# A change to a kernel

A Trainium2 kernel in Tile for eight cores. Each change is traced through the code before it is run; then its result is given, and at the end why.

## The reference

~~~python
import numpy as np
import jax
import jax.numpy as jnp
def _softmax(x, axis=-1):
    return jax.nn.softmax(x, axis=axis)
def _gelu(x):
    return jax.nn.gelu(x, approximate=True)
def _silu(x):
    return jax.nn.silu(x)
def _sigmoid(x):
    return jax.nn.sigmoid(x)
def _layernorm(x, axis=-1, eps=1e-05):
    m = jnp.mean(x, axis=axis, keepdims=True)
    v = jnp.var(x, axis=axis, keepdims=True)
    return (x - m) / jnp.sqrt(v + eps)
def _scatter_add(tgt, idx, src, axis=0):
    return tgt.at[idx].add(src)
def _segment_sum(src, seg, n):
    return jax.ops.segment_sum(src, seg, n)
kernel_name = 'mk_adaln_ffn_d1_seqx_r8_f84b39'
def setup_float32(seed: int=0):
    np.random.seed(seed)
    _w = jnp.asarray
    def _rec_inputs():
        import jax
        import jax.numpy as jnp
        _rk = jax.random.key(0)
        x = -8.015e-05 + 0.9999 * jax.random.normal(jax.random.fold_in(_rk, 1), (16, 128, 256), jnp.float32)
        _lenS = 128 - jax.random.randint(jax.random.fold_in(_rk, 7), (16,), 0, max(1, 128 // 4) + 1, jnp.int32)
        _lenS2 = 128 - jax.random.randint(jax.random.fold_in(_rk, 8), (16,), 0, max(1, 128 // 4) + 1, jnp.int32)
        cond_1024 = 0.00191187 + 0.999416 * jax.random.normal(jax.random.fold_in(_rk, 11), (16, 128), jnp.float32)
        return (x, cond_1024)
    x, cond_1024 = _rec_inputs()
    def _L0_cond_setup():
        import jax, jax.numpy as jnp
        import numpy as np
        B, N, V_DIM, Q_DIM = (32, 100, 256, 128)
        key = jax.random.key(0)
        k1, k2, k3, k4 = jax.random.split(key, 4)
        v = jax.random.normal(k1, (B, N, V_DIM), dtype=jnp.float32)
        q = jax.random.normal(k2, (B, Q_DIM), dtype=jnp.float32)
        W3 = jax.random.normal(k3, (Q_DIM, V_DIM), dtype=jnp.float32) * (1.0 / np.sqrt(Q_DIM))
        b3 = jnp.zeros((V_DIM,), dtype=jnp.float32)
        W2 = jax.random.normal(k4, (V_DIM, V_DIM), dtype=jnp.float32) * (1.0 / np.sqrt(V_DIM))
        b2 = jnp.zeros((V_DIM,), dtype=jnp.float32)
        return {'v': v, 'q': q, 'W3': W3, 'b3': b3, 'W2': W2, 'b2': b2}
    _L0_cond_all = _L0_cond_setup()
    _L0_cond_in = {k: v for k, v in _L0_cond_all.items() if k in ('W3', 'b3', 'W2', 'b2')}
    del _L0_cond_all
    def _L0_ffn_setup():
        import jax, jax.numpy as jnp
        import numpy as np
        EPS = 1e-05
        def _act_quant(x):
            scale = 127.0 / jnp.clip(jnp.max(jnp.abs(x), axis=-1, keepdims=True), EPS)
            return jnp.clip(jnp.round(x * scale), -128.0, 127.0) / scale
        def _weight_quant(w):
            scale = 1.0 / jnp.clip(jnp.mean(jnp.abs(w)), EPS)
            return jnp.clip(jnp.round(w * scale), -1.0, 1.0) / scale
        def _bitlinear(x, w):
            xq = x + jax.lax.stop_gradient(_act_quant(x) - x)
            wq = w + jax.lax.stop_gradient(_weight_quant(w) - w)
            return jnp.einsum('bsd,hd->bsh', xq, wq)
        key = jax.random.key(0)
        k1, k2, k3 = jax.random.split(key, 3)
        B, S, D, H = (4, 512, 256, 1024)
        x = jax.random.normal(k1, (B, S, D), dtype=jnp.float32)
        w1 = jax.random.normal(k2, (H, D), dtype=jnp.float32) * (1.0 / np.sqrt(D))
        w2 = jax.random.normal(k3, (D, H), dtype=jnp.float32) * (1.0 / np.sqrt(H))
        return {'x': x, 'w1': w1, 'w2': w2}
    _L0_ffn_all = _L0_ffn_setup()
    _L0_ffn_in = {k: v for k, v in _L0_ffn_all.items() if k in ('w1', 'w2')}
    del _L0_ffn_all
    return {'x': x, 'cond_1024': cond_1024, 'L0_cond_W3': _L0_cond_in['W3'], 'L0_cond_b3': _L0_cond_in['b3'], 'L0_cond_W2': _L0_cond_in['W2'], 'L0_cond_b2': _L0_cond_in['b2'], 'L0_ffn_w1': _L0_ffn_in['w1'], 'L0_ffn_w2': _L0_ffn_in['w2']}
def reference_float32(x, cond_1024, L0_cond_W3, L0_cond_b3, L0_cond_W2, L0_cond_b2, L0_ffn_w1, L0_ffn_w2):
    import jax
    import jax.numpy as jnp
    def _L0_cond_ref(v, q, W3, b3, W2, b2):
        import jax, jax.numpy as jnp
        import numpy as np
        B, N, V_DIM, Q_DIM = (32, 100, 256, 128)
        q_emb = jax.nn.relu(q @ W3 + b3)
        n = v.shape[1]
        v_sum = jnp.sum(v, axis=1, keepdims=True)
        x = (n * v + v_sum) * q_emb[:, None, :]
        return jax.nn.relu(x @ W2 + b2)
    def _L0_ffn_ref(x, w1, w2):
        import jax, jax.numpy as jnp
        import numpy as np
        EPS = 1e-05
        def _act_quant(x):
            scale = 127.0 / jnp.clip(jnp.max(jnp.abs(x), axis=-1, keepdims=True), EPS)
            return jnp.clip(jnp.round(x * scale), -128.0, 127.0) / scale
        def _weight_quant(w):
            scale = 1.0 / jnp.clip(jnp.mean(jnp.abs(w)), EPS)
            return jnp.clip(jnp.round(w * scale), -1.0, 1.0) / scale
        def _bitlinear(x, w):
            xq = x + jax.lax.stop_gradient(_act_quant(x) - x)
            wq = w + jax.lax.stop_gradient(_weight_quant(w) - w)
            return jnp.einsum('bsd,hd->bsh', xq, wq)
        h = _bitlinear(x, w1)
        h = jax.nn.gelu(h)
        return _bitlinear(h, w2)
    x = x + _L0_ffn_ref(_L0_cond_ref(x, cond_1024, L0_cond_W3, L0_cond_b3, L0_cond_W2, L0_cond_b2), L0_ffn_w1, L0_ffn_w2)
    return x
_drawn_inputs = setup_float32
def setup_float32(seed=0):
    import zlib
    import numpy as np
    out = dict(_drawn_inputs(seed))
    spreads = {'L0_cond_b3': (0.0, 0.1), 'L0_cond_b2': (0.0, 0.1)}
    factors = {}
    for name, (base, spread) in spreads.items():
        noise = np.random.default_rng([zlib.crc32(name.encode()), seed]).standard_normal(out[name].shape)
        drawn = base * np.exp(spread * noise) if base else spread * noise
        out[name] = jnp.asarray(drawn.astype(out[name].dtype))
    for name, factor in factors.items():
        out[name] = (out[name] * factor).astype(out[name].dtype)
    return out
def setup_inputs():
    return {k: jnp.asarray(v).astype(jnp.bfloat16) for k, v in setup_float32(0).items()}
def reference(**inputs):
    out = reference_float32(**{k: v.astype(jnp.float32) for k, v in inputs.items()})
    return jax.tree.map(lambda v: v.astype(jnp.bfloat16), out)
~~~

## The kernel

This version passes the check below.

~~~python
from concourse import bass, mybir
from concourse.libnrt import PhysicalAddress, logical_to_physical_core_id
from concourse.replica_groups import get_dma_mask_from_physical
F32 = mybir.dt.float32
BF = mybir.dt.bfloat16
FP16 = mybir.dt.float16
I16 = mybir.dt.int16
ALU = mybir.AluOpType
ACT = mybir.ActivationFunctionType
AX = mybir.AxisListType
ENG = mybir.EngineType
EPS = 1e-5
GROUPS = [list(range(8))]
SHARD = ("core_a", "core_b", "hbm")
def input_shard_spec():
    return {
        "x": (SHARD, None, None),
        "cond_1024": (SHARD, None),
        "L0_ffn_w1": (SHARD, None),
        "L0_ffn_w2": (None, SHARD),
    }
def kernel(tc, ins, outs):
    nc = tc.nc
    x, cond = ins["x"], ins["cond_1024"]
    W3, b3, W2, b2 = ins["L0_cond_W3"], ins["L0_cond_b3"], ins["L0_cond_W2"], ins["L0_cond_b2"]
    w1, w2 = ins["L0_ffn_w1"], ins["L0_ffn_w2"]
    out = outs[0]
    V, S, G, T, P = nc.vector, nc.scalar, nc.gpsimd, nc.tensor, nc.sync
    with (
        tc.tile_pool(name="sb", bufs=1) as sb,
        tc.tile_pool(name="ps", bufs=1, space=bass.MemoryType.PSUM) as ps,
    ):
        def sbt(shape, dt, name):
            return sb.tile(shape, dt, name=name)
        def bank(shape, dt, name, n):
            return ps.tile(shape, dt, name=name, tag=f"b{n}", bufs=1)
        recv1 = sbt([128, 8], F32, "recv1")
        recv2 = sbt([128, 8], F32, "recv2")
        w1r = [sbt([128, 8, 128], BF, f"w1r{n}") for n in range(2)]
        w1T = [sbt([128, 8, 128], BF, f"w1T{n}") for n in range(2)]
        w2T = sbt([128, 8, 256], BF, "w2T")
        every = [sbt([128, 8, 256], BF, f"every{t}") for t in range(2)]
        ov = out[:, :, :].rearrange("(r t) p d -> t p r d", t=2)
        with (
            tc.manual_schedule(engines={ENG.PE, ENG.Activation, ENG.DVE, ENG.Pool, ENG.SP}),
            tc.collective(
                replica_groups=GROUPS,
                shared_outs=[recv1[:], recv2[:], w1r[0][:], w1r[1][:], w2T[:], every[0][:], every[1][:]],
                sems=8,
            ) as cc,
        ):
            s_m1, s_m2, s_a, s_b, s_w2, *s_o = cc.sems
            w1s = sbt([128, 256], BF, "w1s")
            w2s = sbt([128, 2, 128], BF, "w2s")
            xs = sbt([128, 2, 256], BF, "xs")
            w2c = sbt([128, 2, 256], BF, "w2c")
            w3 = sbt([128, 256], BF, "w3")
            cT = sbt([128, 2], BF, "cT")
            b3T = sbt([128, 2], BF, "b3T")
            ones = sbt([128, 128], BF, "ones")
            V.memset(ones[:], 1.0)
            b2r = sbt([128, 256], BF, "b2r")
            V.memset(b2r[:], 0.0)
            P.dma_start(out=w1s[:], in_=w1[:, :])
            P.dma_start(out=xs[:], in_=x[:, :, :].rearrange("t p d -> p t d"))
            P.dma_start(out=w3[:], in_=W3[:, :])
            P.dma_start(out=cT[:], in_=cond[:, :].rearrange("t p -> p t"))
            P.dma_start(out=b3T[:], in_=b3[:].rearrange("(k p) -> p k", p=128))
            P.dma_start(out=b2r[0:1, :], in_=b2[:].rearrange("(a b) -> a b", a=1))
            P.dma_start(out=w2s[:], in_=w2[:, :].rearrange("(i p) h -> p i h", p=128))
            S.preload_act_table(ACT.Gelu_apprx_tanh)
            ident = sbt([128, 128], BF, "ident")
            G.affine_select(out=ident[:], in_=ones[:], compare_op=ALU.is_equal, fill=0.0,
                            base=0, pattern=[[-1, 128]], channel_multiplier=1)
            G.dma_start(out=w2c[:], in_=W2[:, :].rearrange("(k p) d -> p k d", p=128))
            onesN = sbt([128, 128], F32, "onesN")
            V.memset(onesN[:], 1.0 / 262144.0)
            floor = sbt([128, 8], F32, "floor")
            V.memset(floor[:, 0:7], -1.0)
            V.memset(floor[:, 7:8], EPS)
            frac = sbt([128, 5], F32, "frac")
            V.memset(frac[:, 0:4], 1.0)
            V.memset(frac[:, 4:5], 1.0 / 127.0)
            mm = sbt([128, 128], BF, "mm")
            V.tensor_scalar(mm[:], ident[:], 128.0, 1.0, ALU.mult, ALU.add)
            identh = sbt([128, 128], FP16, "identh")
            V.tensor_copy(identh[:], ident[:])
            dum = bank([128, 128], F32, "dum", 6)
            def bcast(dst, src, sem):
                cc.remote_dma_broadcast_einops(dst, src, remote_sem=sem, repeat="R p f -> S p R f")
            def warm(n):
                for _ in range(n):
                    T.matmul(dum[:, 0:128], lhsT=ones[:], rhs=ones[:], start=True, stop=True)
            acc1 = sbt([128, 1], F32, "acc1")
            acc2 = sbt([128, 1], F32, "acc2")
            V.tensor_reduce(acc1[:], w1s[:], AX.X, ALU.add, apply_absolute_value=True)
            cc.remote_dma_broadcast_einops(recv1[:].rearrange("p (r f) -> p r f", f=1), acc1[:], remote_sem=s_m1, repeat="R p f -> S p R f")
            cc.wait_inc(s_m1, 16, acquire=[recv1[:]])
            pw1 = [bank([128, 2, 64], BF, f"pw1{n}", 1 + n) for n in range(2)]
            px = [bank([128, 2, 128], F32, f"px{k}", 3 + k) for k in range(2)]
            pq = [bank([128, 2], F32, f"pq{k}", 5 + 2 * k) for k in range(2)]
            wo = [sbt([128, 2, 64], BF, f"wo{n}") for n in range(2)]
            warm(17)
            for n in range(2):
                for k in range(2):
                    T.transpose(pw1[n][:, k, :], w1s[n * 64:n * 64 + 64, k * 128:(k + 1) * 128],
                                ident[n * 64:n * 64 + 64, n * 64:n * 64 + 64])
            for n in (1, 0):
                S.activation(wo[n][:], pw1[n][:], ACT.Copy)
            bcast(w1r[0][:], wo[0][:].rearrange("p k h -> p (k h)"), s_a)
            cc.wait_inc(s_a, 16, acquire=[w1r[0][:]])
            bcast(w1r[1][:], wo[1][:].rearrange("p k h -> p (k h)"), s_b)
            cc.wait_inc(s_b, 16, acquire=[w1r[1][:]])
            warm(3)
            for t in range(2):
                for k in range(2):
                    T.matmul(px[k][:, t, :], lhsT=xs[:, t, k * 128:(k + 1) * 128], rhs=mm[:], start=True, stop=True)
            for k in range(2):
                T.matmul(pq[k][:], lhsT=w3[:, k * 128:(k + 1) * 128], rhs=cT[:], start=True, stop=True)
            warm(5)
            qe = [sbt([128, 2], F32, f"qe{k}") for k in range(2)]
            V.tensor_scalar(qe[0][:], pq[0][:], b3T[:, 0:1], 0.0, ALU.add, ALU.max)
            S.activation(qe[1][:], pq[1][:], ACT.Relu, bias=b3T[:, 1:2])
            xq = sbt([128, 2, 2, 128], BF, "xq")
            for t in range(2):
                V.tensor_scalar(xq[:, t, 0, :], px[0][:, t, :], qe[0][:, t:t + 1], None, ALU.mult)
                S.activation(xq[:, t, 1, :], px[1][:, t, :], ACT.Copy, scale=qe[1][:, t:t + 1])
            py = [bank([128, 256], F32, f"py{t}", 6 * t) for t in range(2)]
            pw2 = bank([128, 256], BF, "pw2", 2)
            p1 = bank([128, 2, 8], F32, "p1", 7)
            m1 = [sbt([128, 1], F32, f"m1{t}") for t in range(2)]
            r1 = [sbt([128, 1], F32, f"r1{t}") for t in range(2)]
            sc1 = [sbt([128, 1], F32, f"sc1{t}") for t in range(2)]
            yb = [sbt([128, 256], BF, f"yb{t}") for t in range(2)]
            yqT = sbt([128, 2, 2, 128], BF, "yqT")
            junk = [sbt([128, 256], BF, f"junk{t}") for t in range(2)]
            pyT = [bank([128, 2, 128], BF, f"pyT{t}", 3 + t) for t in range(2)]
            th = [sbt([128, 8], F32, f"th{i}") for i in range(2)]
            mean1, mean2 = th[0][:, 7:8], th[1][:, 7:8]
            rw = [sbt([128, 1], F32, f"rw{i}") for i in range(2)]
            wi = [sbt([128, 8, 128], I16, f"wi{n}") for n in range(2)]
            absw2 = sbt([128, 256], BF, "absw2")
            w2r = sbt([128, 256], BF, "w2r")
            w2i = sbt([128, 256], I16, "w2i")
            w2p = sbt([128, 256], BF, "w2p")
            def ymm(t):
                T.matmul(py[t][:], lhsT=ones[:], rhs=b2r[:], start=True, stop=False)
                for k in range(2):
                    T.matmul(py[t][:], lhsT=xq[:, t, k, :], rhs=w2c[:, k, :], start=False, stop=(k == 1))
            def wmean(i, recv):
                T.matmul(p1[:, i, :], lhsT=onesN[:], rhs=recv[:], start=True, stop=True)
            def wscan(i):
                V.tensor_tensor_scan(th[i][:], p1[:, i, :], floor[:], 0.0, ALU.add, ALU.max)
            def wrec(i):
                V.reciprocal(rw[i][:], th[i][:, 7:8])
            def kh(w, k):
                return w[:, :, k * 64:(k + 1) * 64]
            def yred(t):
                V.tensor_scalar(junk[t][:], py[t][:], 1.0 / 127.0, EPS / 127.0, ALU.mult, ALU.max, accum_out=m1[t][:])
            def ytr(t):
                for k in range(2):
                    T.transpose(pyT[t][:, k, :], yb[t][:, k * 128:(k + 1) * 128], ident[:])
            def yev(t):
                V.tensor_scalar(yqT[:, t, :, :], pyT[t][:], 128.0, 128.0, ALU.max, ALU.subtract)
            def yact(t):
                S.activation(yb[t][:], py[t][:], ACT.Copy, scale=r1[t][:], bias=128.0)
            T.matmul(py[0][:], lhsT=ones[:], rhs=b2r[:], start=True, stop=False)
            for k in range(2):
                T.matmul(py[0][:], lhsT=xq[:, 0, k, :], rhs=w2c[:, k, :], start=False, stop=(k == 1))
            wmean(0, recv1)
            ymm(1)
            S.activation(absw2[:], w2s[:].rearrange("p i h -> p (i h)"), ACT.Abs, accum_out=acc2[:])
            bcast(recv2[:].rearrange("p (r f) -> p r f", f=1), acc2[:], s_m2)
            cc.wait_inc(s_m2, 16, acquire=[recv2[:]])
            for i in range(2):
                T.transpose(pw2[:, i * 128:(i + 1) * 128], w2s[:, i, :], ident[:])
            dum = bank([128, 128], F32, "dum2", 5)
            warm(8)
            yred(0)
            wscan(0)
            V.reciprocal(r1[0][:], m1[0][:])
            wrec(0)
            yact(0)
            ytr(0)
            wmean(1, recv2)
            yred(1)
            V.tensor_scalar(kh(wi[0], 0), kh(w1r[0], 0), rw[0][:], 1.0, ALU.mult, ALU.min)
            V.tensor_tensor(sc1[0][:], m1[0][:], mean1, ALU.mult)
            V.reciprocal(r1[1][:], m1[1][:])
            V.tensor_scalar(kh(w1T[0], 0), kh(wi[0], 0), 1.0, -1.0, ALU.min, ALU.max)
            G.tensor_scalar(kh(wi[0], 1), kh(w1r[0], 1), rw[0][:], 0.0, ALU.mult, ALU.add)
            G.tensor_scalar(kh(wi[1], 0), kh(w1r[1], 0), rw[0][:], 0.0, ALU.mult, ALU.add)
            S.activation(kh(wi[1], 1), kh(w1r[1], 1), ACT.Copy, scale=rw[0][:])
            yact(1)
            S.activation(w2r[:], pw2[:], ACT.Copy)
            yev(0)
            V.tensor_scalar(kh(w1T[0], 1), kh(wi[0], 1), 1.0, -1.0, ALU.min, ALU.max)
            V.tensor_scalar(kh(w1T[1], 1), kh(wi[1], 1), 1.0, -1.0, ALU.min, ALU.max)
            wscan(1)
            V.tensor_scalar(kh(w1T[1], 0), kh(wi[1], 0), 1.0, -1.0, ALU.min, ALU.max)
            wrec(1)
            G.tensor_scalar(sc1[1][:], m1[1][:], mean1, 1.0, ALU.mult, ALU.mult)
            G.tensor_scalar(w2i[:], w2r[:], rw[1][:], 0.0, ALU.mult, ALU.add)
            g = [sbt([128, 8, 128], F32, f"g{t}") for t in range(2)]
            nm = (2, 5)
            m2 = [sbt([128, nm[t]], F32, f"m2{t}") for t in range(2)]
            s2 = [sbt([128, nm[t]], F32, f"s2{t}") for t in range(2)]
            r2 = [sbt([128, 1], F32, f"r2{t}") for t in range(2)]
            sc2 = [sbt([128, 1], F32, f"sc2{t}") for t in range(2)]
            hq = [sbt([128, 8, 128], FP16, f"hq{t}") for t in range(2)]
            hqT = [sbt([128, 8, 128], BF, f"hqT{t}") for t in range(2)]
            phb = {(0, 0): 1, (0, 1): 5, (1, 0): 6, (1, 1): 7}
            pob = {(0, 0): 2, (0, 1): 0, (1, 0): 6, (1, 1): 7}
            pT, po = {}, {}
            def ffn1(t, n):
                ph = bank([128, 8, 64], F32, f"ph{t}{n}", phb[t, n])
                for i, k in enumerate((n, 1 - n)):
                    T.matmul(ph[:], lhsT=yqT[:, t, k, :], rhs=w1T[n][:, :, k * 64:(k + 1) * 64], start=(i == 0), stop=(i == 1))
                S.activation(g[t][:, :, n * 64:(n + 1) * 64], ph[:], ACT.Gelu_apprx_tanh, scale=sc1[t][:])
            def hmax(t, n, i, a=0, b=8):
                V.tensor_reduce(m2[t][:, i:i + 1], g[t][:, a:b, n * 64:(n + 1) * 64], AX.XY, ALU.max, apply_absolute_value=True)
            def last(t):
                return s2[t][:, nm[t] - 1:nm[t]]
            def hscan(t):
                V.tensor_tensor_scan(s2[t][:], m2[t][:], frac[:, 5 - nm[t]:], EPS, ALU.max, ALU.mult)
            def hrec(t):
                V.reciprocal(r2[t][:], last(t))
            def oscale(t):
                V.tensor_tensor(sc2[t][:], last(t), mean2, ALU.mult)
            def quant(e, t, a, b):
                e.tensor_scalar(hq[t][:, a:b, :], g[t][:, a:b, :], r2[t][:], 1536.0, ALU.mult, ALU.add)
            def quant_s(t, a, b):
                S.activation(hq[t][:, a:b, :], g[t][:, a:b, :], ACT.Copy, scale=r2[t][:], bias=1536.0)
            def tr(t, a, n, b):
                pT[t, a] = bank([128, n, 128], FP16, f"pT{t}{a}", b)
                for c in range(n):
                    T.transpose(pT[t, a][:, c, :], hq[t][:, a + c, :], identh[:])
            def ev(t, a, n=2):
                V.tensor_scalar(hqT[t][:, a:a + n, :], pT[t, a][:], 1536.0, None, ALU.subtract)
            def ev_s(t, a, n=2):
                S.activation(hqT[t][:, a:a + n, :], pT[t, a][:], ACT.Copy, bias=-1536.0)
            border = [[2, 3, 4, 5, 0, 1, 6, 7], [0, 1, 6, 7, 2, 3, 4, 5]]
            def mm2(t, a, b, h):
                if a == 0:
                    po[t, h] = bank([128, 128], F32, f"po{t}{h}", pob[t, h])
                for i in range(a, b):
                    c = border[t][i]
                    T.matmul(po[t, h][:], lhsT=hqT[t][:, c, :], rhs=w2T[:, c, h * 128:(h + 1) * 128], start=(i == 0), stop=(i == 7))
            def outp(t, h):
                n = slice(h * 128, h * 128 + 128)
                V.scalar_tensor_tensor(every[t][:, 0, n], po[t, h][:], sc2[t][:], xs[:, t, n], ALU.mult, ALU.add)
            ffn1(0, 0)
            ytr(1)
            ffn1(0, 1)
            yev(1)
            V.tensor_scalar(w2p[:], w2i[:], 1.0, -1.0, ALU.min, ALU.max)
            bcast(w2T[:], w2p[:], s_w2)
            cc.wait_inc(s_w2, 16, acquire=[w2T[:]])
            ffn1(1, 0)
            ffn1(1, 1)
            hmax(0, 0, 0)
            hmax(0, 1, 1)
            hmax(1, 0, 0, 0, 1)
            hscan(0)
            hmax(1, 0, 1, 1, 2)
            hrec(0)
            hmax(1, 0, 2, 2, 3)
            quant(V, 0, 2, 4)
            quant(G, 0, 0, 2)
            quant_s(0, 4, 6)
            quant_s(0, 6, 8)
            dum = bank([128, 128], F32, "dum3", 0)
            warm(6)
            for a, b in ((2, 4), (4, 1), (0, 3), (6, 5)):
                tr(0, a, 2, b)
            hmax(1, 0, 3, 3, 8)
            hmax(1, 1, 4)
            ev_s(0, 2)
            ev_s(0, 4)
            ev(0, 0)
            ev_s(0, 6)
            hscan(1)
            oscale(0)
            hrec(1)
            quant(V, 1, 0, 2)
            quant_s(1, 2, 5)
            quant(G, 1, 6, 8)
            mm2(0, 0, 2, 0)
            mm2(0, 0, 2, 1)
            mm2(0, 2, 8, 0)
            outp(0, 0)
            quant(V, 1, 5, 6)
            mm2(0, 2, 8, 1)
            for a, n, b in ((0, 1, 4), (1, 1, 1), (6, 2, 3), (2, 2, 5), (4, 2, 2)):
                tr(1, a, n, b)
            outp(0, 1)
            ev_s(1, 0, 1)
            ev_s(1, 1, 1)
            ev(1, 6)
            ev_s(1, 2)
            ev(1, 4)
            oscale(1)
            mm2(1, 0, 1, 0)
            mm2(1, 0, 1, 1)
            mm2(1, 1, 2, 0)
            mm2(1, 1, 2, 1)
            mm2(1, 2, 8, 0)
            outp(1, 0)
            mm2(1, 2, 8, 1)
            outp(1, 1)
            for arm in tc.SwitchCoreId([ENG.Pool, ENG.SP]):
                rank = arm.logical % 8
                base = arm.logical - rank
                root = logical_to_physical_core_id(base, arm.node_id_4)
                pa = PhysicalAddress.from_phys(root, node_id=arm.node_id_4)
                masks = [0] + [
                    get_dma_mask_from_physical(logical_to_physical_core_id(base + r, arm.node_id_4), root)
                    for r in range(1, 8)]
                incs = [bin(m).count("1") for m in masks]
                near = [r for r in range(1, 8) if incs[r] == 16]
                far = [r for r in range(1, 8) if incs[r] != 16]
                cuts = [near[:2], near[2:] + far[:2], far[2:]]
                sems = [s_m1, s_m2, s_a] + s_o
                parts = [(t, sems[3 * t + i], rs) for t in range(2) for i, rs in enumerate(cuts)]
                def store(t, rs, q=P):
                    while rs:
                        n = 1
                        while n < len(rs) and rs[n] - rs[n - 1] == rs[1] - rs[0]:
                            n += 1
                        sl = slice(rs[0], rs[n - 1] + 1, rs[1] - rs[0] if n > 1 else 1)
                        q.dma_start(out=ov[t][:, sl, :], in_=every[t][:, sl, :])
                        rs = rs[n:]
                if rank == 0:
                    for h in range(2):
                        n = slice(h * 128, h * 128 + 128)
                        P.dma_start(out=ov[0][:, 0:1, n], in_=every[0][:, 0:1, n])
                    store(1, [0], G)
                    for i, (t, sem, rs) in enumerate(parts):
                        cc.wait_inc(sem, (1 if rs == cuts[2] else 2) * sum(incs[r] for r in rs), acquire=[every[t][:, r, :] for r in rs])
                        store(t, sorted(rs))
                else:
                    for t in range(2):
                        sem = [p[1] for p in parts if p[0] == t and rank in p[2]][0]
                        for n in ([slice(0, 256)] if rank in cuts[2] else [slice(0, 128), slice(128, 256)]):
                            cc.remote_dma(every[t][:, rank, n], every[t][:, 0, n], remote_sem=sem,
                                          pid=pa.pnc, routing_id=pa.rid, dma_engine_mask=masks[rank])
~~~

## The check

Each version is built for the chip and then run in the instruction-level simulator with its race detector on. The run must end, and the outputs must be finite and agree with the reference within bounds. A version can fail by a data race, a semaphore race, a deadlock, NaN or inf, wrong values, a read of memory that it has not written, or a refusal by the build. The simulator fills memory that was never written with NaN and refuses most reads of bytes that still belong to an earlier tile. Tile gives a tile its slot at its first write; tiles of one tag take their slots in the order in which the code first writes them, while other ready work may be reordered; a deadlock over slots is found when the kernel is built. The race detector takes semaphore waits and drains, with what follows from them, as order. Queue order serves between TensorE's matmuls and transposes, except in the row-tile case below; on another engine it does not order a compute instruction's write after an earlier compute instruction's read, whatever the distance. It also counts as data races, when nothing orders them, two engines on one PSUM bank and 32-partition quadrant, reads included; two matmuls from different row tiles of one tiling mode into one bank and quadrant; and two Pool instructions in which different Q7 cores both read or both write the same 16 partitions, the cores being counted from each operand's start partition. A wait on an engine's compute instruction covers its earlier compute instructions. Most reads of SBUF or PSUM bytes last written under another tensor's name are refused, padding included.

## Change 1, to the kernel above

~~~diff
--- before.py
+++ after.py
@@ -253,7 +253,7 @@
             ytr(1)
             ffn1(0, 1)
             yev(1)
-            V.tensor_scalar(w2p[:], w2i[:], 1.0, -1.0, ALU.min, ALU.max)
+            G.tensor_scalar(w2p[:], w2i[:], 1.0, 0.0, ALU.mult, ALU.add)
             bcast(w2T[:], w2p[:], s_w2)
             cc.wait_inc(s_w2, 16, acquire=[w2T[:]])
             ffn1(1, 0)
~~~

### Trace

1. The diff has one hunk. `V.tensor_scalar(w2p[:], w2i[:], 1.0, -1.0, ALU.min, ALU.max)` becomes `G.tensor_scalar(w2p[:], w2i[:], 1.0, 0.0, ALU.mult, ALU.add)`. The engine goes from Vector to Pool, and both ALU operations and one scalar change. It touches `w2i` (int16, [128, 256]) and `w2p` (BF, [128, 256]), both in SBUF. No PSUM bank, semaphore constant, tag or shape changes.

2. Is the operand set legal on Pool? The Trainium skill says GpSimd cannot access PSUM; both `w2p` and `w2i` come from `sbt`, so they are in SBUF. The form `G.tensor_scalar(..., ALU.mult, ALU.add)` already stands in `G.tensor_scalar(w2i[:], w2r[:], rw[1][:], 0.0, ALU.mult, ALU.add)`. The new instruction has immediates only, reads int16 and writes bf16. Integers of this size are exact in fp32 and bf16. Nothing here gives the build a reason to refuse.

3. Are the bytes of `w2i` written before the read? The preceding Pool work is `G.tensor_scalar(sc1[1][:], ...)` and then the write of `w2i`. Both `w2i` operands cover partitions 0-127, so core k reads back partitions 16k to 16k+15, which the same core wrote. The Pool hazard described for consecutive instructions needs a different core as the writer, and Tile tracks the read after write through the tile's access history. This pair does not race.

4. Who reads `w2p` afterwards? `bcast(w2T[:], w2p[:], s_w2)` reads it, and `cc.wait_inc(s_w2, 16, acquire=[w2T[:]])` follows. The producer is now Pool instead of Vector, and the source dependency is on the same tile name. `w2p` has one write and one reader, so no reuse can collide. The increment count on `s_w2` is untouched. The lines that issue the broadcast inside the helper are not printed, but the wait and its value are as before.

5. Does any wait disappear along with the removed Vector instruction? That instruction waited for Pool's write of `w2i`. The next Vector work is `hmax(0, 0, 0)`, which reads `g[0]` from ScalarE and has its own dependency. The next Pool compute instruction is `quant(G, 0, 0, 2)`, which reads `g[0]` and `r2[0]` and writes `hq[0]`, none of it shared with the new instruction. No cycle forms: the broadcast waits on Pool, and Pool waits on `w2r` and `rw[1]`, both of which come earlier.

6. What values does `w2p` hold now? `absw2` with `accum_out=acc2[:]` gives partial sums of |w2|. `wmean(1, recv2)` multiplies by 1/262144 = 1/(256*1024), and `wscan(1)` gives the mean. `wrec(1)` then gives `rw[1]` = 1/mean. So `w2i` is the rounded w2/mean, and the reference next applies `jnp.clip(jnp.round(w * scale), -1.0, 1.0)`. The removed line was that clip. The new line computes w2i * 1.0 + 0.0, an identity.

7. Does another line clip w2? `w2T` is filled only by the broadcast and is read in `mm2` as `rhs=w2T[:, c, h * 128:(h + 1) * 128]`. The remaining `ALU.min, ALU.max` lines with 1.0 and -1.0 write `w1T[0]` and `w1T[1]` from `wi`, the w1 path. `pw2` and `w2r` are plain copies. No line clips w2.

8. How large is the error? w2 is normal with standard deviation 1/32, so mean |w| is about 0.798/32 = 0.025 and w/mean has standard deviation 1.25. It rounds to magnitude 2 or more when |w/mean| > 1.5, that is |z| > 1.2, about 23 % of the entries. About 18 % become ±2, about 4 or 5 % become ±3, and a few go to ±4 or beyond. The reference holds ±1 in all of them. The squared error per entry is about 0.18*1 + 0.04*4 plus a tail, or about 0.4, against a reference mean square of about 0.69. The second product is therefore off by some 70 to 80 % in relative rms.

9. Could the residual `xs` hide that? `outp` adds `po * sc2` to `xs`. The mixing matrix `mm` multiplies x by 128 and adds the row sum, so y and gelu(h) are tens to hundreds, and the FFN term is far larger than x, which is of order 1. The error reaches the output almost undiluted. Every value stays finite.

10. Weighing the findings: legality, ordering and the semaphores close on steps 2 to 5. The missing clip is certain on every schedule and is the only fault found. The run should end with finite outputs far from the reference.

Verdict before the run: it gives wrong values (chance of passing: 2 in 100).

### Result

The version gave wrong values.

~~~text
AssertionError: relative error 7.856397e-01 > 2e-2
assert 0.7856396511893516 < 0.02
~~~

## Trying a fix

Steps 6 to 8 found this fault: the reported relative error of 7.856397e-01 against 2e-2 fits their estimate of 70 to 80 %. The Pool line that writes `w2p` must apply the bounds 1.0 and -1.0 before `bcast` sends it; the engine need not change back.

~~~diff
--- before.py
+++ after.py
@@ -254,5 +254,5 @@
             ffn1(0, 1)
             yev(1)
-            G.tensor_scalar(w2p[:], w2i[:], 1.0, 0.0, ALU.mult, ALU.add)
+            G.tensor_scalar(w2p[:], w2i[:], 1.0, -1.0, ALU.min, ALU.max)
             bcast(w2T[:], w2p[:], s_w2)
             cc.wait_inc(s_w2, 16, acquire=[w2T[:]])
~~~

The line stays on Pool and clips the rounded int16 values to -1, 0 and 1, which bf16 holds exactly, so `w2T` again carries what the reference multiplies by. Operands, partitions, tile names and semaphore counts stay as in the failing version, which ran to its comparison. The one new risk is `ALU.min` with `ALU.max` on Pool, a pair that the printed kernel uses only on Vector; a refusal seems unlikely. Chance of passing: 92 in 100.

The patched version passed the check.

The run confirms that Pool takes `ALU.min` with `ALU.max` from int16 into bf16 here and that the outputs are within bounds; the patched version was not run on a chip. The patch cures the fault with one line, adds no order and keeps the move to Pool. It gives up only the `mult`/`add` pair, the faulty part. The w1 clips are unchanged, so no other place needs mending. The try says that the Pool line must clip before `bcast`, which is stricter than the rule: a clip of `w2T` after its wait and before `mm2` reads it would give the same weights (not run).

## Why change 1 failed

The rule comes from the reference: `jnp.clip(jnp.round(w * scale), -1.0, 1.0)` makes the weight ternary, so both bounds must be applied before a matmul reads it. Before the change, the Vector line that wrote `w2p` supplied both bounds between the rounding and `bcast`. The fault is arithmetic, so a chip would give wrong outputs too (not run).

The trace in hindsight. The verdict before the run was right. Steps 6 and 7 decided it: the removed line was the clip, and no other line bounds w2 on its way to `w2T`. Step 8 recounts well: |z| > 1.197 gives 23.1 % of entries, and sqrt(0.398/0.69) is 0.76. The failing run also bears out step 9, that x hardly dilutes the error. Two side remarks are wrong without touching the verdict. Step 4 says that the lines inside the helper are not printed, but the body of `bcast` is printed; only the inside of `cc.remote_dma_broadcast_einops` is not. Step 7 calls `pw2` a plain copy, but `T.transpose` writes it; a transpose bounds nothing either. The patched version keeps the line on Pool and passes, which agrees with steps 2 to 5 on legality and order.

To carry over. When a two-operation `tensor_scalar` changes its ALU operations along with its engine, work out the new function and check that each bound of the reference that the values can exceed is still made by some line before the arithmetic that depends on it. A bound that the values cannot exceed needs no line: the kernel has none for the clip of the scaled activations to -128 and 127, because the scale already keeps them within 127.
